# A change to a kernel

A Trainium2 kernel in raw Bass. Each change is traced through the code before it is run; then its result is given, and at the end why.

## The inputs

From the reference program:

~~~python
kernel_name = 'mk_conv_seq_d4_conv_nhwc512_r4_7338f1'
~~~

The reference program's inputs, by name, type and shape:

~~~text
x: float32 [8, 32, 32, 128]
L0_conv_gn_scale: float32 [128]
L0_conv_gn_bias: float32 [128]
L0_conv_w_qkv: float32 [128, 384]
L0_conv_w_out: float32 [128, 128]
L0_conv_b_out: float32 [128]
L1_conv_t: float32 [8]
L1_conv_gn_scale: float32 [128]
L1_conv_gn_bias: float32 [128]
L1_conv_w_qkv: float32 [128, 384]
L1_conv_b_qkv: float32 [384]
L1_conv_w_out: float32 [128, 128]
L1_conv_b_out: float32 [128]
L2_conv_ln_g: float32 [128]
L2_conv_ln_b: float32 [128]
L2_conv_Wq: float32 [128, 128]
L2_conv_bq: float32 [128]
L2_conv_Wk: float32 [128, 128]
L2_conv_bk: float32 [128]
L2_conv_Wv: float32 [128, 128]
L2_conv_bv: float32 [128]
L2_conv_Wp: float32 [128, 128]
L2_conv_bp: float32 [128]
L3_conv_gamma: float32 [128]
L3_conv_beta: float32 [128]
L3_conv_wq: float32 [128, 128]
L3_conv_bq: float32 [128]
L3_conv_wk: float32 [128, 128]
L3_conv_bk: float32 [128]
L3_conv_wv: float32 [128, 128]
L3_conv_bv: float32 [128]
L3_conv_wp: float32 [128, 128]
L3_conv_bp: float32 [128]
~~~

## The kernel

This version passes the check below. Parts that the changes do not touch are left out, as marked.

~~~python
from contextlib import ExitStack
import numpy as np
import concourse.bass as bass
from concourse import mybir
P = 128
IMAGES, TOKENS, CHANNELS = 8, 1024, 128
HEADS, HD = 8, 16
GROUP = 4
KT = TOKENS // P
HALF = TOKENS // 2
QT = KT // 2
LAYERS_WITH_HEADS = 2
HEAD_STAGES = [(0, 0), (0, 1)] + [s for i in range(IMAGES - 2) for s in ((1, i), (0, i + 2))] + [(1, 6), (1, 7)]
FULL_STAGES = [(2, 0), (2, 1)] + [s for i in range(IMAGES - 2) for s in ((3, i), (2, i + 2))] + [(3, 6), (3, 7)]
FULLS_AFTER = {4: 1, 6: 2, 8: 2, 10: 2, 12: 2, 14: 2, 15: 5}
ROUNDS_OF_STAGE = 4
STAGE_SLOTS = KT * ROUNDS_OF_STAGE
ROUNDS = ROUNDS_OF_STAGE * len(HEAD_STAGES)
SLOTS = KT * ROUNDS
TILES = GROUP * KT
PROB_RING = 3
WORK_BANKS = 3
SUMS = 8
HEAD_SCALE = float(HD) ** -0.5
FULL_SCALE = float(CHANNELS) ** -0.5
GN_EPS, LN_EPS = 1e-5, 1e-3
Q_PART = [0, 0, 1]
K_PART = [0, 1, 0]
PARTS = 2
PARTS_RING = 3
STACK = HD * len(Q_PART)
SHIFT = 2
SHIFTS = 2 * SHIFT
ROWS = P // 2
HEAD_PAIRS = HEADS // 2
F32, F32R = mybir.dt.float32, mybir.dt.float32r
ALU = mybir.AluOpType
ACT = mybir.ActivationFunctionType
AX_X = mybir.AxisListType.X
GN_STEPS, LN_STEPS = 8, 8
NO_BANK = ("stats", "apply", "lnstats0", "lnstats1", "lnapply0", "lnapply1")
SMALL = ("gn1", "gn2")
TAKEN_BY_ACT = ("in", "up", "back", "v")
PROJECTIONS = ("k0", "k1", "q0", "q1", "v0", "v1")
SPLIT = ("k0", "k1", "q0", "q1")
NORM = ("stats", "gn1", "gn2", "apply")
def half_of(name):
    return int(name[-1]) if name[-1] in "01" else 0
def kind_of(name):
    return name if name in ("gn1", "gn2") else name.rstrip("01")
class Plan:
    FIRST_TILES = 40
    def __init__(self):
        self.beats, self.head_beat, self.full_beat = [], {}, {}
        n = 0
        for g in range(len(HEAD_STAGES)):
            for s in range(STAGE_SLOTS):
                self.head_beat[g, s] = len(self.beats)
                self.beats.append(("head", STAGE_SLOTS * g + s))
            for _ in range(KT * FULLS_AFTER.get(g, 0)):
                self.full_beat[n] = len(self.beats)
                self.beats.append(("full", n))
                n += 1
        self.full_tiles = n
        self.full_index = {s: k for k, s in enumerate(FULL_STAGES)}
        self.head_index = {s: g for g, s in enumerate(HEAD_STAGES)}
        self.extra, self.available = {}, {}
        self.place_chunks()
        self.tiles = self.place_tiles()
        self.shifted = set()
        self.order = self.first()
        for b in range(len(self.beats)):
            self.order += self.beat(b)
        m = self.full_tiles // 2 - 1
        self.order += self.full_values(2 * m + 1) + [("y", m)]
        self.place_remainders()
        self.count()
    def in_pairs(self, item):
        return item[0] in ("pair", "scores", "turn") or item[0] == "chunk" and item[1] not in NO_BANK + SMALL
    def place_remainders(self):
        for n in reversed(range(len(self.order))):
            if self.order[n][0] != "chunk" or self.order[n][1] not in SPLIT:
                continue
            at, uses = n + 1, 0
            while at < len(self.order) and self.order[at][0] not in ("tile", "write"):
                uses += self.in_pairs(self.order[at])
                if uses == 2:
                    break
                at += 1
            else:
                at += at < len(self.order) and self.order[at][0] == "tile"
            self.order.insert(at, ("rest", *self.order[n][1:]))
    def put(self, beat, *items):
        self.extra.setdefault(beat, []).extend(items)
    def h(self, g, slot):
        return self.head_beat[g, 0] + slot
    def f(self, k, t):
        return self.full_beat[KT * k] + t
    def chain(self, beat, layer, image, names):
        for n in names:
            for m in n.split("+"):
                self.put(beat, ("chunk", m, layer, image))
            beat += 1
        return beat
    def project(self, beat, layer, image, names):
        end = self.chain(beat, layer, image, names)
        if layer < LAYERS_WITH_HEADS:
            g = self.head_index[layer, image]
            at = {}
            for n in names:
                for m in n.split("+"):
                    at[m] = beat
                beat += 1
            for c, n in enumerate(SPLIT):
                self.put(at[n] + 1, ("write", g, c))
                if c % 2:
                    self.put(at[n] + 2, ("read", g, n[0]))
            self.available[g] = at["q1"]
        return end
    def place_chunks(self):
        h, f, put = self.h, self.f, self.put
        one = list(PROJECTIONS)
        two = ["k0+k1+q0+q1", "v0+v1"]
        ln = ["up", "lnstats0", "lnstats1", "lnapply0", "lnapply1", "back"]
        ln_fast = ["up", "lnstats0+lnstats1", "lnapply0+lnapply1", "back"]
        last = IMAGES - 1
        for i in range(IMAGES):
            g0, g1 = self.head_index[0, i], self.head_index[1, i]
            k2, k3 = self.full_index[2, i], self.full_index[3, i]
            if i == 1:
                self.project(h(0, 1), 0, i, one)
            if i >= 2:
                at = h(g0 - 2, {2: 16, 3: 23, 4: 18}.get(i, 14))
                put(at - 3, ("load", i))
                at = self.chain(at, 0, i, ["in", "stats", "gn1", "gn2"])
                self.chain(at + (1 if i == 4 else 0), 0, i, ["apply"])
                self.project(h(g0 - 1, 1), 0, i, one)
            self.chain(h(g0, 28), 0, i, ["out0"])
            self.chain(h(g0 + 1, 4), 0, i, ["out1"])
            late = i in (0, last)
            self.chain(h(g0 + 1, 5 if i == 0 else 7), 1, i, NORM)
            if late:
                self.project(h(g1 - 1, 9 if i == 0 else 11), 1, i, one)
            elif g1 - 2 in FULLS_AFTER:
                self.project(h(g1 - 1, 0) - KT * FULLS_AFTER[g1 - 2] + 3, 1, i, ["k0", "k1", "q0", "q1", "v0+v1"])
            else:
                self.project(h(g1 - 1, 1), 1, i, one)
            self.chain(h(g1, 28), 1, i, ["out0"])
            if i == 0:
                self.chain(h(g1 + 1, 4), 1, i, ["out1"])
            else:
                put(h(g1, 31) + 1, ("chunk", "out1", 1, i))
            if i < 2:
                end = self.chain(h(2 * i + 3, 6 if i == 0 else 1), 2, i, ln)
                self.project(end + 1, 2, i, one)
            elif i < last:
                self.chain(f(k2 - 1, 1), 2, i, ln_fast)
                self.project(h(2 * i + 3, 1), 2, i, one)
            else:
                self.project(self.chain(f(k2 - 1, 1), 2, i, ln_fast), 2, i, two)
            up = ["up", *NORM]
            if i < last - 2:
                at = h(2 * i + 6, 1 if 2 * i + 6 == 14 else 13)
                self.project(self.chain(at, 3, i, up), 3, i, one)
            elif i == last - 2:
                self.project(self.chain(h(15, 13), 3, i, up), 3, i, one)
            else:
                self.project(self.chain(f(k3 - 1, 1), 3, i, ["up", "stats", "gn1+gn2", "apply"]), 3, i, two)
    def place_tiles(self):
        ready = [0] * len(HEAD_STAGES)
        for g, b in self.available.items():
            slots = self.STACK_SLOTS
            while slots > 0:
                slots -= 1 if self.beats[b][0] == "head" else 2
                b += 1
            ready[g] = b
        tiles = [(r, n) for r in range(ROUNDS) for n in range(TILES)]
        ends = len(self.beats)
        time, most, least = [0.0], [self.FIRST_TILES], [self.FIRST_TILES]
        for b, (kind, _) in enumerate(self.beats):
            time.append(time[-1] + (1.0 if kind == "head" else self.FULL_BEAT_WEIGHT))
            most.append(TILES * ROUNDS_OF_STAGE * sum(r <= b for r in ready))
            least.append(0)
        for r in range(1, ROUNDS):
            due, slots = self.head_beat[r // ROUNDS_OF_STAGE, KT * (r % ROUNDS_OF_STAGE)], self.DUE_BEFORE
            while slots > 0 and due > 0:
                due -= 1
                slots -= 1.0 if self.beats[due][0] == "head" else self.FULL_BEAT_WEIGHT
            for b in range(max(due, ready[r // ROUNDS_OF_STAGE] + 5), ends + 1):
                least[b] = max(least[b], TILES * (r + 1))
        least = [min(low, high) for low, high in zip(least, most)]
        done, at = [float(self.FIRST_TILES)], 0
        while at < ends:
            low, high, low_at, high_at, to = -1.0, 1e9, at, at, at
            while to < ends and low <= high:
                to += 1
                span = time[to] - time[at]
                if (least[to] - done[at]) / span >= low:
                    if (least[to] - done[at]) / span > high:
                        to, slope = high_at, high
                        break
                    low, low_at = (least[to] - done[at]) / span, to
                if (most[to] - done[at]) / span <= high:
                    if (most[to] - done[at]) / span < low:
                        to, slope = low_at, low
                        break
                    high, high_at = (most[to] - done[at]) / span, to
            else:
                to, slope = low_at, low
            done += [done[at] + slope * (time[b] - time[at]) for b in range(at + 1, to + 1)]
            at = to
        counts = [int(d + 1e-6) for d in done]
        at = {b: tiles[counts[b]:counts[b + 1]] for b in range(ends)}
        at[-1] = tiles[:self.FIRST_TILES]
        return at
    STACK_SLOTS = 11
    FULL_BEAT_WEIGHT = 1.6
    DUE_BEFORE = 5
    def first(self):
        order = [("load", 0), ("constants",), ("load", 1), ("merge",)]
        for i in range(2):
            order += [("chunk", n, 0, i) for n in ("in", *NORM)]
            if i == 0:
                for n in PROJECTIONS:
                    order.append(("chunk", n, 0, i))
                    if n in SPLIT:
                        order.append(("write", i, SPLIT.index(n)))
                    if n in ("k1", "q1"):
                        order.append(("read", i, n[0]))
                order.append(("biases",))
        return order + sum(self.tiles_of(-1), [])
    def tiles_of(self, b):
        groups = []
        for r, n in self.tiles.get(b, []):
            groups.append([("tile", r, n)])
            if n == 3 and r > 0 and ("shift", r - 1) not in self.shifted:
                groups[-1].append(("shift", r - 1))
                self.shifted.add(groups[-1][-1])
        for r, n in self.tiles.get(b - 1, [])[-1:]:
            if n == TILES - 1 and ("shift", r) not in self.shifted:
                groups[:1] = [(groups[0] if groups else []) + [("shift", r)]]
                self.shifted.add(("shift", r))
        return groups
    PATTERNS = {0: "PCPV", 1: "TPCPV", 2: "TPCTPV", 3: "TPCTPTV", 4: "TPCTTPTV"}
    def beat(self, b):
        kind, n = self.beats[b]
        groups, extra = self.tiles_of(b), list(self.extra.get(b, []))
        kinds = [self.beats[a][0] if 0 <= a < len(self.beats) else None for a in range(b - 2, b + 3)]
        def take(count):
            taken = sum(groups[:count], [])
            del groups[:count]
            return taken
        if kind == "head":
            r, s = n // KT, n % KT
            first, second = kinds[1] == "full", kinds[0] == "full" and kinds[1] == "head"
            own = not first and not second
            pairs = [("pair", 2 * n), ("pair", 2 * n + 1)] if own else []
            values = []
            if first:
                values.append(("y", self.beats[b - 1][1] // 2))
            elif n > 0:
                values.append(("values", n - 1))
                if s == 0:
                    values.append(("outputs", r - 1))
            if s == 3 and r % 4 in (3, 0) and r > 0 and not self.follows_full(n - 3):
                values.append(("back", r - 1))
            order = []
            for step in self.PATTERNS[min(4, len(groups))]:
                if step == "P" and pairs:
                    order.append(pairs.pop(0))
                elif step == "T" and groups:
                    order += groups.pop(0)
                elif step == "V":
                    order += values
                elif step == "C":
                    order += extra
            order += sum(groups, [])
            if kinds[3] == "full":
                m = self.beats[b + 1][1]
                order += [("scores", m), ("values", n), ("outputs", r), ("scores", m + 1)]
                groups = self.tiles_of(b + 1)
                order += take(len(groups) - 2) + [("back", r)] + take(2)
            return order
        if kinds[1] == "head":
            groups = []
        m = n // 2
        order = [("turn", n)]
        if n % 2 and kinds[0] == "full":
            order.append(("y", m - 1))
        order += take(2)
        if kinds[4] == "full":
            order.append(("scores", n + 2))
        elif "head" in kinds[3:]:
            u = self.beats[b + (1 if kinds[3] == "head" else 2)][1]
            order.append(("pair", 2 * u + (1 if kinds[3] == "head" else 0)))
        if kinds[1] == "full":
            order += self.full_values(n - 1)
        order += take(len(groups)) + extra
        if kinds[3] == "head":
            u = self.beats[b + 2][1]
            order += self.full_values(n)[:QT // 2] + [("pair", 2 * u)]
            order += self.full_values(n)[QT // 2:] + [("pair", 2 * u + 1)]
        return order
    def full_values(self, n):
        return [("pv", n // 2, QT * (n % 2) + k) for k in range(QT)]
    def follows_full(self, u):
        b = self.head_beat[u // STAGE_SLOTS, u % STAGE_SLOTS]
        return b > 0 and self.beats[b - 1][0] == "full"
    def count(self):
        self.bank, self.before, held, n = {}, {}, {}, 0
        self.use, self.takes, self.chunks = {}, {}, []
        self.gn, self.ln, self.roots, self.tile_nth = {}, {}, {}, {}
        self.pairs_before, pairs_held = {}, {}
        self.probs_before, probs_held = {}, {}
        self.outs_before, outs_held = {}, None
        self.tmp_before, tmp_held = {}, None
        ring = 0
        self.half, self.rows_first, self.upper = {}, {}, {}
        for item in self.order:
            kind = item[0]
            if kind == "tile":
                self.tile_nth[item] = len(self.tile_nth)
                rows = item[2] % 2
            if kind == "pair":
                self.rows_first[item] = 1 - rows
            if kind in ("tile", "shift") or kind == "chunk" and item[1] in SMALL:
                bank = n % WORK_BANKS
                n += 1
                self.bank[item], self.before[item] = bank, held.get(bank)
                held[bank] = item
            elif self.in_pairs(item):
                self.half[item] = ring % 2
                ring += 1
                self.pairs_before[item] = pairs_held.get(self.half[item])
                pairs_held[self.half[item]] = item
            if kind == "shift" or kind == "chunk" and item[1] not in NO_BANK:
                self.use[item] = len(self.use)
            if kind == "chunk" and item[1] in SPLIT:
                self.upper[item[1:]] = len(self.upper)
            elif kind in ("shift", "rest") or kind == "chunk" and item[1] not in NO_BANK:
                taken = ("chunk", *item[1:]) if kind == "rest" else item
                self.takes[taken] = sum(self.taker(c) == self.taker(item) for c in self.takes)
            if kind == "chunk" and item[1] == "stats":
                self.gn[item[2:]] = len(self.gn)
            if kind == "chunk" and item[1] == "lnstats0":
                self.ln[item[2:]] = len(self.ln)
            if kind == "chunk" and item[1] in ("gn2", "lnstats1"):
                self.roots[item[2:]] = len(self.roots)
        phase = []
        first = {}
        for b, (kind, n) in enumerate(self.beats):
            if kind == "head":
                phase.append(n)
                if b + 1 == len(self.beats) or self.beats[b + 1][0] == "full":
                    for u in phase:
                        first[u] = phase[0]
                    phase = []
        self.prob = {u: (u - first[u] + 2) % PROB_RING for u in first}
        for b, (kind, n) in enumerate(self.beats):
            if kind == "head":
                at = self.prob[n]
                self.probs_before["exp", n] = probs_held.get(at)
                probs_held[at] = ("values", n)
            else:
                if n % 2 == 0:
                    at = 2 - n // 2 % 2
                    self.probs_before["turn", n // 2] = probs_held.get(at)
                    probs_held[at] = ("pv", n // 2)
                if self.beats[b - 1][0] == "head":
                    start, before = n, probs_held.get(0)
                self.probs_before["f_exp", n] = before if n - start < 2 else ("turned", n - 2)
                probs_held[0] = ("turned", n)
        for item in self.order:
            if item[0] == "values" and item[1] % KT == 0:
                self.outs_before["values", item[1] // KT], outs_held = outs_held, ("outputs", item[1] // KT)
            if item[0] == "pv" and item[2] == 0:
                self.outs_before["pv", item[1]], outs_held = outs_held, ("y", item[1])
        for item in self.order:
# ... lines 379 to 387 left out
    def taker(self, item):
        return "act" if item[0] == "chunk" and kind_of(item[1]) in TAKEN_BY_ACT else "dve"
def attention_blocks(nc, x, weights, vectors, averages, out):
    plan = Plan()
    with ExitStack() as ctx:
        def sb(name, shape, dt=F32):
            return ctx.enter_context(nc.sbuf_tensor(name, shape, dt))
        def psum(name, shape, dt=F32):
            return ctx.enter_context(nc.psum_tensor(name, shape, dt))
        def sem(name):
            return ctx.enter_context(nc.semaphore(name))
# ... lines 399 to 412 left out
        k_full = sb("k_full", [P, 2, PARTS, TOKENS], F32R)
# ... lines 414 to 448 left out
        def w_of(layer, n):
            return w[:, (3 * layer + n) * P:(3 * layer + n + 1) * P]
        def w_out(layer, g=0):
            n = 12 + (2 * layer + g if layer < 2 else 2 + layer)
            return w[:, n * P:(n + 1) * P]
        def vec_of(layer, n):
            return vec[:, 5 * layer + n:5 * layer + n + 1]
        pairs = psum("pairs", [P, 2, 2, HALF])
        outs = psum("outs", [P, HALF])
        work = psum("work", [P, WORK_BANKS, HALF])
        scratch = {n: nc.dram_tensor(f"{n}_scratch", [len(Q_PART), HD, 2, HEADS, HALF], F32, kind="Internal").ap()
# ... lines 460 to 481 left out
        upper_ready = sem("upper_ready")
# ... lines 483 to 505 left out
        y_stored = [sem("y0_stored"), sem("y1_stored")]
        def taken(*chunk):
            item = chunk if chunk[0] == "shift" else ("chunk", *chunk)
            return taken_by[plan.taker(item)], plan.takes[item] + 1
        def bank_of(item):
            if item in plan.bank:
                return work[:, plan.bank[item], :]
            both = pairs[:, plan.half[item], :, :]
            return both[:, 0, :] if item[0] == "chunk" and item[1][-1] in "01" else both.rearrange("p a k -> p (a k)")
        def tiles_of(half):
            return slice(QT * half, QT * (half + 1))
        def columns_of(half):
            return slice(HALF * half, HALF * (half + 1))
        def heads_of(r):
            return GROUP // 2 * (r // 2 % 2), r % 2, r // ROUNDS_OF_STAGE % 2
        def h_of(layer, i):
            return h1[:, i % 2, :] if layer == 1 else h[:, :]
        def normed_of(layer, i):
            return tmp_columns if layer == 3 else x0[:, i % 2, :]
        def loaded_image(i):
            return y2[:, 1, :, :] if i == 1 else tmp[:, :, :]
        def image_at(tensor, i):
            return tensor[i].rearrange("(p j) c -> p j c", j=KT)
        def full_stage(n):
            return (n // KT, *FULL_STAGES[n // KT])
        def parts_of(name, layer, i):
            if layer < LAYERS_WITH_HEADS:
                both = parts[:, (4 * plan.head_index[layer, i] + SPLIT.index(name)) % PARTS_RING, :, :]
            else:
                to = q_full if name[0] == "q" else k_full
                both = to[:, plan.full_index[layer, i] % 2, :, columns_of(half_of(name))]
            return both[:, 0, :], both[:, 1, :]
        def bias_of(name, layer):
            return qbias[:, layer:layer + 1] if name[0] == "q" else vec_of(layer, 3)
        def y_done(layer, i, pairs_of_tiles):
            return f_y, QT * plan.full_index[layer, i] + pairs_of_tiles
        def tmp_free(use):
            before = plan.tmp_before[use]
            if before is None:
                return None
            if before[0] == "load":
                return taken("in", 0, before[1])
            if before[0] == "ln":
                return taken("back", 2, before[1])
            return h_ready, plan.gn[3, before[1]] + 1
        with nc.Block() as block:
            @block.sync
            def _(sp):
                def load(i):
                    if i >= 2:
                        sp.wait_ge(*tmp_free(("load", i)))
                    sp.dma_start(loaded_image(i), image_at(x, i)).then_inc(image_loaded[i % 2], 16)
                def write(g, c):
                    n, half, at = SPLIT[c][0], half_of(SPLIT[c]), (4 * g + c) % PARTS_RING
                    sp.wait_ge(*taken(SPLIT[c], *HEAD_STAGES[g]))
                    if g > 0:
                        sp.wait_ge(stacked[n], 32 * g)
                    for b, part in enumerate(K_PART if n == "k" else Q_PART):
                        to = scratch[n][b, :, half, :, :].rearrange("r h t -> h r t")
                        sp.dma_start(to, parts[:, at, part, :].bitcast(F32)).then_inc(parts_out[at], 16)
                def read(g, n):
                    to, first = (ks, 0) if n == "k" else (qs, 2)
                    if g == 0:
                        sp.wait_ge(ones_ready if n == "k" else zeros_ready, 2)
                    if g >= 2:
                        sp.wait_ge(pair_full, 2 * STAGE_SLOTS * (g - 1))
                    for c in range(4 * g + first, 4 * g + first + 2):
                        sp.wait_ge(parts_out[c % PARTS_RING], 48 * (c // PARTS_RING + 1))
                    for half in range(2):
                        rows = to[ROWS * half:ROWS * half + STACK, g % 2, :, :, :].rearrange("r a m t -> r (a m) t")
                        heads = scratch[n].rearrange("b r a (m h) t -> h (b r) (a m) t", h=2)
                        sp.dma_start(rows.bitcast(F32), heads[half]).then_inc(stacked[n], 16)
                def shift(r):
                    first, a, i = heads_of(r)
                    sp.wait_ge(*taken("shift", r))
                    for half in range(2):
                        for j in range(SHIFT):
                            at = ROWS * (half + 1) - SHIFT + j
                            row = qs[at:at + 1, i, a, first:first + GROUP // 2, :]
                            part = shift_parts[TILES // 4 * half:TILES // 4 * (half + 1), j, :]
                            sp.dma_start(row.rearrange("o h (n q) -> o (h n) q", n=QT).bitcast(F32),
                                         part.bitcast(F32)).then_inc(shift_in[r % 2], 16)
                def store(m):
                    k, layer, i = full_stage(2 * m)
                    final = k + 1 == len(FULL_STAGES)
                    if layer != 3 or m % 2 == 0 and not final:
                        return
                    tiles = slice(2 * (m % QT) - (0 if final else 2), 2 * (m % QT) + 2)
                    sp.wait_ge(f_y, m + 1)
                    sp.dma_start(image_at(out, i)[:, tiles, :], y2[:, i % 2, tiles, :]
                                 ).then_inc(y_stored[i % 2], 16)
# ... lines 597 to 623 left out
            def _(pool):
                def inverse_root(layer, i):
                    n = KT if layer == 2 else 1
                    if layer == 2:
                        pool.wait_ge(ln_step, LN_STEPS * plan.ln[layer, i] + 6)
                    else:
                        pool.wait_ge(*taken("gn2", layer, i))
                    nc.gpsimd.tensor_tensor(rstd[:, 0:n], var_eps[:, 0:n], minus_half[:, 0:n],
                                            ALU.pow).then_inc(rstd_ready, 1)
                def scale_outputs(r):
                    g, half = r // 2 % 2, r % 2
                    pool.wait_ge(o_inverse, r + 1)
                    if r >= ROUNDS_OF_STAGE:
                        pool.wait_ge(o_ready, 2 * (r // ROUNDS_OF_STAGE - 1) + half + 1)
                    inv = o_inv[:, :].unsqueeze(2).to_broadcast([P, HALF // 32, HD])
                    nc.gpsimd.tensor_tensor(o_both[:, half, :, HD * g:HD * (g + 1)], o_turn[:, :, 0:HD], inv,
                                            ALU.mult).then_inc(o_scaled, 1)
                def add_bias(layer, i):
                    if layer == 2:
                        pool.wait_ge(ln_step, LN_STEPS * (plan.ln[layer, i] + 1))
                        to = x2tok[:, :, :]
                    else:
                        pool.wait_ge(*taken("up", 3, i))
                        to = y2[:, i % 2, :, :]
                    if plan.full_index[layer, i] == 0:
                        pool.wait_ge(biases_ready, 1)
                    bias = obias_row[:, layer - 2, :].unsqueeze(1).to_broadcast([P, KT, CHANNELS])
                    nc.gpsimd.tensor_tensor(to, to, bias, ALU.add).then_inc(skip_ready, 1)
# ... lines 652 to 667 left out
            def _(act):
                def chunk(item):
# ... lines 670 to 707 left out
                    last.then_inc(taken_by["act"], 1)
                def shift(r):
                    act.wait_ge(bank_full, plan.use["shift", r] + 1)
                    if r > 0:
                        act.wait_ge(shift_in[(r - 1) % 2], 16 * SHIFTS * ((r + 1) // 2))
                    nc.scalar.copy(shift_parts[:, 0, :], bank_of(("shift", r))[0:TILES // 2, 0:P]
                                   ).then_inc(shift_hi, 1)
                def probs_free(use):
                    before = plan.probs_before[use]
                    if before is None:
                        return
                    kind, n = before
                    if kind == "values":
                        act.wait_ge(pv_done, n + 1)
                    elif kind == "turned":
                        act.wait_ge(f_turned, n + 1)
                    elif kind == "pv":
                        act.wait_ge(f_pv, n + 1)
                def exp(t):
                    u, n = t // 2, t % 2
                    if n == 0:
                        probs_free(("exp", u))
                    act.wait_ge(pair_full, t + 1)
                    nc.scalar.activation(probs[:, plan.prob[u], 2 * n:2 * n + 2, :],
                                         pairs[:, plan.half["pair", t], :, :], ACT.Exp,
                                         scale=HEAD_SCALE).then_inc(exp_done, 1)
                def full_exp(n):
                    act.wait_ge(f_max, n + 1)
                    probs_free(("f_exp", n))
                    nc.scalar.activation(p_full[:, n % 2, :], bank_of(("scores", n)), ACT.Exp,
                                         bias=neg_max1[:, n % SUMS:n % SUMS + 1],
                                         accum_out=sum1[:, n % SUMS:n % SUMS + 1]).then_inc(f_exp, 1)
                def full_copy(n):
                    act.wait_ge(f_turned, n + 1)
                    m = n // 2
                    if n % 2 == 0:
                        probs_free(("turn", m))
                    nc.scalar.copy(pT_full[m % 2][:, :, P * (n % 2):P * (n % 2 + 1)],
                                   bank_of(("turn", n)).rearrange("p (k q) -> p k q", q=P)).then_inc(f_copied, 1)
                act.wait_ge(qbias_ready, 4)
                for item in plan.order:
# ... lines 749 to 760 left out
            def _(dve):
                def chunk(item):
# ... lines 763 to 768 left out
                    if kind == "stats":
                        dve.wait_ge(*taken({0: "in", 1: "out1", 3: "up"}[layer], 0 if layer == 1 else layer, i))
                        for t in range(2):
                            nc.vector.bn_stats(stats[:, t, :], normed_of(layer, i)[:, columns_of(t)]
# ... lines 773 to 775 left out
                    elif kind == "gn1":
                        dve.wait_ge(bank_full, plan.use[item] + 1)
                        nc.vector.tensor_copy(gmean[:, :], bank_of(item)[:, 0:1]).then_inc(taken_by["dve"], 1)
                        dve.wait_ge(*taken(name, layer, i))
                        nc.vector.tensor_tensor(dev[:, :], mv[:, 0, 0:1], gmean[:, :], ALU.subtract
                                                ).then_inc(gn_step, 1)
# ... lines 782 to 800 left out
                    elif kind == "lnstats":
                        if half == 0:
                            dve.wait_ge(*taken("up", layer, i))
                        for j in range(QT * half, QT * (half + 1)):
                            last = nc.vector.bn_stats(stats[:, j, :], x2tok[:, j, :])
# ... lines 806 to 822 left out
                    elif kind == "out":
# ... lines 824 to 827 left out
                        nc.vector.scalar_tensor_tensor(x_of[:, i % 2, columns_of(half)], bank_of(item),
                                                       obias[:, layer:layer + 1], x_of[:, i % 2, columns_of(half)],
                                                       ALU.add, ALU.add).then_inc(taken_by["dve"], 1)
                def rest(name, layer, i):
                    upper, to = parts_of(name, layer, i)
                    dve.wait_ge(upper_ready, plan.upper[name, layer, i] + 1)
                    nc.vector.scalar_tensor_tensor(to, bank_of(("chunk", name, layer, i)), bias_of(name, layer),
                                                   upper.bitcast(F32), ALU.add, ALU.subtract
                                                   ).then_inc(taken_by["dve"], 1)
                def shift(r):
                    dve.wait_ge(shift_hi, r + 1)
                    nc.vector.tensor_tensor(shift_parts[:, 1, :], bank_of(("shift", r))[0:TILES // 2, 0:P],
                                            shift_parts[:, 0, :].bitcast(F32), ALU.subtract
                                            ).then_inc(taken_by["dve"], 1)
                def tile_maximum(r, n):
                    t = plan.tile_nth["tile", r, n]
                    dve.wait_ge(tile_full, t + 1)
                    column = TILES // 2 * (n % 2) + n // 2
                    nc.vector.tensor_reduce(part_max[:, r % 2, column:column + 1], bank_of(("tile", r, n)),
                                            AX_X, ALU.max, negate=True).then_inc(tile_max, 1)
                    if n == TILES - 1:
                        dve.wait_ge(tile_max, t + 1)
                        nc.vector.tensor_reduce(neg_max[:, r % 2, :],
                                                part_max[:, r % 2, :].rearrange("p (n a) -> p n a", a=2),
                                                AX_X, ALU.min).then_inc(max_ready, 1)
                def turn_outputs(r):
                    dve.wait_ge(pv_done, KT * (r + 1))
                    if r > 0:
                        dve.wait_ge(o_scaled, r)
                    nc.vector.transpose(o_turn[:, :, :].rearrange("p b c -> p (b c)"), outs[:, :]
                                        ).then_inc(o_turned, 1)
                    dve.wait_ge(o_turned, r + 1)
                    nc.vector.reciprocal(o_inv[:, :], o_turn[:, :, HD]).then_inc(o_inverse, 1)
                def turn_back(r):
                    dve.wait_ge(o_scaled, r + 1)
                    if r > ROUNDS_OF_STAGE:
                        last_out = ("out1", *HEAD_STAGES[r // ROUNDS_OF_STAGE - 1])
                        if r % 2:
                            last_out = ("out0", *HEAD_STAGES[r // ROUNDS_OF_STAGE])
                        dve.wait_ge(bank_full, plan.use["chunk", *last_out] + 1)
                    elif r % 2:
                        dve.wait_ge(bank_full, plan.use["chunk", "out0", *HEAD_STAGES[0]] + 1)
                    nc.vector.transpose(oT[:, :],
                                        o_both[:, r % 2, :, :].rearrange("p b c -> p (b c)")).then_inc(o_ready, 1)
                def full_max(n):
                    dve.wait_ge(f_scores, n + 1)
                    nc.vector.tensor_reduce(neg_max1[:, n % SUMS:n % SUMS + 1],
                                            bank_of(("scores", n)), AX_X, ALU.max, negate=True).then_inc(f_max, 1)
                def full_inverse(n):
                    dve.wait_ge(f_exp, n + 1)
                    nc.vector.reciprocal(inv1[:, n % SUMS:n % SUMS + 1], sum1[:, n % SUMS:n % SUMS + 1]
                                         ).then_inc(f_inv, 1)
# ... lines 880 to 895 left out
                def zeros(half):
                    first = ROWS * half + ROWS // 2
                    nc.vector.memset(q_stack[first:first + ROWS // 2, :].bitcast(F32), 0.0).then_inc(zeros_ready, 1)
# ... lines 899 to 905 left out
                for item in plan.order:
# ... lines 907 to 909 left out
                    elif kind == "biases":
# ... lines 911 to 914 left out
                        for layer in (2, 3):
                            nc.vector.tensor_scalar(w_of(layer, 0), w_of(layer, 0), FULL_SCALE, None, ALU.mult
                                                    ).then_inc(scaled_ready, 1)
                        for n, column in enumerate((22, 23, 14, 19)):
                            nc.vector.tensor_copy(bias_columns[:, n, :],
                                                  vec[:, column:column + 1].to_broadcast([P, P])
# ... lines 921 to 930 left out
                        nc.vector.tensor_copy(w_of(3, 2), outs[:, 2 * P:3 * P]).then_inc(products_kept, 1)
                    elif kind == "tile":
                        tile_maximum(*item[1:])
                    elif kind == "rest":
                        rest(*item[1:])
                    elif kind == "shift":
                        shift(item[1])
                    elif kind == "outputs":
                        turn_outputs(item[1])
                    elif kind == "back":
                        turn_back(item[1])
                    elif kind == "scores":
                        full_max(item[1])
                    elif kind == "turn":
                        full_inverse(item[1])
                    elif kind == "y":
                        full_output(item[1])
            @block.tensor
            def _(pe):
                def wait_for_bank(item):
                    before = plan.before[item]
                    if before is None:
                        return
                    if before[0] == "tile":
                        pe.wait_ge(tile_max, plan.tile_nth[before] + 1)
                    elif before[0] == "shift":
                        pe.wait_ge(*taken(*before))
                    else:
                        pe.wait_ge(*taken(*before[1:]))
                def turn(bank, blocks, source):
                    for n, j in enumerate(blocks):
                        last = nc.tensor.transpose(bank[:, P * n:P * (n + 1)], source(j), ident)
                    return last
                def chunk(item):
                    _, name, layer, i = item
                    if name in NO_BANK:
                        return
                    kind, half = kind_of(name), half_of(name)
                    bank = bank_of(item)
                    if name in SMALL:
                        wait_for_bank(item)
                    else:
                        wait_for_pairs(item)
                    if kind == "in":
                        pe.wait_ge(image_loaded[i % 2], 16 * (i // 2 + 1))
                        last = turn(bank, range(KT), lambda j: loaded_image(i)[:, j, :])
                    elif kind == "up" and layer == 2:
                        pe.wait_ge(*taken("out1", 1, i))
                        last = turn(bank, range(KT), lambda j: h1[:, i % 2, P * j:P * (j + 1)])
                    elif kind == "up":
                        pe.wait_ge(*y_done(2, i, QT))
                        last = turn(bank, range(KT), lambda j: y2[:, i % 2, j, :])
                    elif kind == "back":
                        pe.wait_ge(ln_step, LN_STEPS * (plan.ln[layer, i] + 1))
                        last = turn(bank, range(KT), lambda j: tmp[:, j, :])
                    elif kind == "gn1":
                        pe.wait_ge(gn_step, GN_STEPS * plan.gn[layer, i] + 3)
                        last = nc.tensor.matmul(bank[:, 0:1], group_avg[layer], mv[:, 0, 0:1],
                                                start=True, stop=True)
                    elif kind == "gn2":
                        pe.wait_ge(gn_step, GN_STEPS * plan.gn[layer, i] + 5)
                        last = nc.tensor.matmul(bank[:, 0:1], group_avg[layer], var_in[:, :],
                                                start=True, stop=True)
                    elif kind in ("q", "k", "v"):
                        if layer == 2:
                            pe.wait_ge(*taken("back", 2, i))
                        else:
                            pe.wait_ge(h_ready, plan.gn[layer, i] + 1)
                        if (layer, i) == (0, 0):
                            pe.wait_ge(weights_loaded, 16)
                        if kind == "v":
                            if (layer, i) == (2, 0):
                                pe.wait_ge(products_kept, 2)
                            for j in range(QT):
                                t = QT * half + j
                                last = nc.tensor.matmul(bank[:, P * j:P * (j + 1)],
                                                        h_of(layer, i)[:, P * t:P * (t + 1)], w_of(layer, 2),
                                                        start=True, stop=True)
                        else:
                            if (name, layer, i) == ("q0", 2, 0):
                                pe.wait_ge(scaled_ready, 2)
                            last = nc.tensor.matmul(bank, w_of(layer, "qk".index(kind)),
                                                    h_of(layer, i)[:, columns_of(half)], start=True, stop=True)
                    elif kind == "out":
                        pe.wait_ge(weights_merged, 16 * GROUP)
                        pe.wait_ge(o_ready, 2 * plan.head_index[layer, i] + half + 1)
                        last = nc.tensor.matmul(bank, w_out(layer), oT[:, :], start=True, stop=True)
                    last.then_inc(bank_full, 1)
                def shift(r):
                    wait_for_bank(("shift", r))
                    pe.wait_ge(max_ready, r + 1)
                    nc.tensor.transpose(bank_of(("shift", r))[0:TILES // 2, 0:P], neg_max[:, r % 2, :], ident
                                        ).then_inc(bank_full, 1)
                def score_tile(r, n):
                    first, a, i = heads_of(r)
                    heads, t, keys, half = first + n // (2 * KT), n // 4 % QT, n // 2 % 2, n % 2
                    rows = slice(ROWS * half, ROWS * (half + 1) - SHIFT)
                    if n == 0 and r % ROUNDS_OF_STAGE == 0:
                        for name in "kq":
                            pe.wait_ge(stacked[name], 32 * (r // ROUNDS_OF_STAGE + 1))
                    wait_for_bank(("tile", r, n))
                    nc.tensor.matmul(bank_of(("tile", r, n)), qs[rows, i, a, heads, P * t:P * (t + 1)],
                                     ks[rows, i, keys, heads, :], start=True, stop=True).then_inc(tile_full, 1)
                def wait_for_pairs(item):
                    before = plan.pairs_before[item]
                    if before is None:
                        return
                    if before[0] == "pair":
                        pe.wait_ge(exp_done, before[1] + 1)
                    elif before[0] == "scores":
                        pe.wait_ge(f_exp, before[1] + 1)
                    elif before[0] == "turn":
                        pe.wait_ge(f_copied, before[1] + 1)
                    else:
                        pe.wait_ge(*taken(*before[1:]))
                def pair(t):
                    u, n = t // 2, t % 2
                    r, key = u // KT, u % KT
                    first, a, i = heads_of(r)
                    if key == 0 and n == 0:
                        pe.wait_ge(shift_in[r % 2], 16 * SHIFTS * (r // 2 + 1))
                    wait_for_pairs(("pair", t))
                    start = plan.rows_first["pair", t]
                    for half in (start, 1 - start):
                        rows = slice(ROWS * half, ROWS * (half + 1))
                        last = nc.tensor.matmul(pairs[:, plan.half["pair", t], half, :],
                                                ks[rows, i, key // QT, first + n, P * (key % QT):P * (key % QT + 1)],
                                                qs[rows, i, a, first + n, :], start=True, stop=True)
                    last.then_inc(pair_full, 1)
                def wait_for_outs(before):
                    if before is None:
                        return
                    if before[0] == "outputs":
                        pe.wait_ge(o_turned, before[1] + 1)
                    else:
                        pe.wait_ge(f_y, before[1] + 1)
                def values(u):
                    r, key = u // KT, u % KT
                    first, a, i = heads_of(r)
                    pe.wait_ge(exp_done, 2 * (u + 1))
                    if key == 0:
                        before = plan.outs_before["values", r]
                        if r == 0:
                            pe.wait_ge(products_kept, 2)
                        wait_for_outs(before)
                    for n in range(GROUP):
                        at = (HD + 1) * (2 * first + n)
                        last = nc.tensor.matmul(outs[2 * HD * n:2 * HD * (n + 1), :],
                                                v_heads[:, i, key, at:at + 2 * HD],
                                                probs[:, plan.prob[u], n, :],
                                                start=key == 0, stop=key == KT - 1)
                    last.then_inc(pv_done, 1)
                def full_scores(n):
                    k, layer, i = full_stage(n)
                    if n % KT == 0:
                        pe.wait_ge(*taken("q1", layer, i))
                    wait_for_pairs(("scores", n))
                    queries = slice(P * (n % KT), P * (n % KT + 1))
                    products = list(zip(Q_PART, K_PART))
                    for q, key in products:
                        for half in range(2):
                            last = nc.tensor.matmul(pairs[:, plan.half["scores", n], half, :],
                                                    q_full[:, k % 2, q, queries], k_full[:, k % 2, key, columns_of(half)],
                                                    start=(q, key) == products[0], stop=(q, key) == products[-1])
                    last.then_inc(f_scores, 1)
                def full_turn(n):
                    pe.wait_ge(f_exp, n + 1)
                    wait_for_pairs(("turn", n))
                    turn(bank_of(("turn", n)), range(KT), lambda j: p_full[:, n % 2, P * j:P * (j + 1)]
                         ).then_inc(f_turned, 1)
                def full_values(m, step):
                    at, layer, i = full_stage(2 * m)
                    j = step // QT
                    if step == 0:
                        pe.wait_ge(*taken("v1", layer, i))
                        wait_for_outs(plan.outs_before["pv", m])
                    if step % QT == 0:
                        pe.wait_ge(f_copied, 2 * m + j + 1)
                    for k in range(2 * (step % QT), 2 * (step % QT) + 2):
                        last = nc.tensor.matmul(outs[:, P * j:P * (j + 1)], pT_full[m % 2][:, k, P * j:P * (j + 1)],
                                                v_full[:, at % 2, k, :], start=k == 0, stop=k == KT - 1)
                    if step == KT - 1:
                        last.then_inc(f_pv, 1)
                def biases():
# ... lines 1115 to 1132 left out
                for item in plan.order:
# ... lines 1134 to 1136 left out
                    elif kind == "biases":
                        biases()
                    elif kind == "tile":
                        score_tile(*item[1:])
                    elif kind == "shift":
                        shift(item[1])
                    elif kind == "pair":
                        pair(item[1])
                    elif kind == "values":
                        values(item[1])
                    elif kind == "scores":
                        full_scores(item[1])
                    elif kind == "turn":
                        full_turn(item[1])
                    elif kind == "pv":
                        full_values(*item[1:])
def kernel(**inputs):
# ... lines 1154 to 1158 left out
    C = CHANNELS
    def by_kind(w):
        return w.reshape(w.shape[0], HEADS, 3, HD).transpose(0, 2, 1, 3).reshape(w.shape[0], 3 * C)
    def padded(w):
        n = w.shape[1]
        rows = np.zeros((HEADS, 2 * HD, n), w.dtype)
        rows[:, :HD] = w.reshape(HEADS, HD, n)
        return rows.reshape(2, P, n).transpose(1, 0, 2).reshape(P, 2 * n)
# ... lines 1167 to 1174 left out
    vectors = np.stack([
# ... lines 1176 to 1180 left out
        axis=1)
    block8 = np.kron(np.eye(C // 8), np.full((8, 8), 1 / 8)).astype(np.float32)
    block4 = np.kron(np.eye(C // 4), np.full((4, 4), 1 / 4)).astype(np.float32)
    averages = np.concatenate([block8, block4,
                               np.eye(C, dtype=np.float32)], axis=1)
# ... lines 1186 to 1189 left out
    args = [nc.dram_tensor(n, v.shape, _mybir.dt.from_np(v.dtype), kind="ExternalInput").ap()
            for n, v in arrays.items()]
    out = nc.dram_tensor("out", (IMAGES, TOKENS, C), _mybir.dt.float32, kind="ExternalOutput").ap()
# ... lines 1193 to 1196 left out
~~~

## The check

Each version is built for the chip and then run in the instruction-level simulator with its race detector on. The run must end, and the outputs must be finite and agree with the reference within bounds. A version can fail by a data race, a semaphore race, a deadlock, NaN or inf, wrong values, a read of memory that it has not written, or a refusal by the build. The simulator fills memory that was never written with NaN and refuses most reads of bytes that still belong to an earlier tile.

## Change 1, to the kernel above

~~~diff
--- before.py
+++ after.py
@@ -43,6 +43,7 @@
 TAKEN_BY_ACT = ("in", "up", "back", "v")
 PROJECTIONS = ("k0", "k1", "q0", "q1", "v0", "v1")
 SPLIT = ("k0", "k1", "q0", "q1")
+HALVES = PROJECTIONS + ("out0", "out1")
 NORM = ("stats", "gn1", "gn2", "apply")
 def half_of(name):
     return int(name[-1]) if name[-1] in "01" else 0
@@ -68,6 +69,8 @@
         self.place_chunks()
         self.tiles = self.place_tiles()
         self.shifted = set()
+        self.narrow = {c for b, (kind, _) in enumerate(self.beats) if kind == "full"
+                       for c in self.extra.get(b, []) if c[0] == "chunk" and c[1] in HALVES}
         self.order = self.first()
         for b in range(len(self.beats)):
             self.order += self.beat(b)
@@ -76,20 +79,26 @@
         self.place_remainders()
         self.count()
     def in_pairs(self, item):
-        return item[0] in ("pair", "scores", "turn") or item[0] == "chunk" and item[1] not in NO_BANK + SMALL
+        return (item[0] in ("pair", "scores", "turn") or
+                item[0] == "chunk" and item[1] not in NO_BANK + SMALL and item not in self.narrow)
+    def in_work(self, item):
+        return (item[0] in ("tile", "shift") or item[0] == "chunk" and item[1] not in NO_BANK and
+                not self.in_pairs(item))
     def place_remainders(self):
         for n in reversed(range(len(self.order))):
-            if self.order[n][0] != "chunk" or self.order[n][1] not in SPLIT:
+            item = self.order[n]
+            if item[0] != "chunk" or item[1] not in SPLIT:
                 continue
-            at, uses = n + 1, 0
+            at, pairs, works = n + 1, 0, 0
             while at < len(self.order) and self.order[at][0] not in ("tile", "write"):
-                uses += self.in_pairs(self.order[at])
-                if uses == 2:
+                pairs += self.in_pairs(self.order[at])
+                works += self.in_work(self.order[at])
+                if pairs == 2 or works == WORK_BANKS:
                     break
                 at += 1
             else:
                 at += at < len(self.order) and self.order[at][0] == "tile"
-            self.order.insert(at, ("rest", *self.order[n][1:]))
+            self.order.insert(at, ("rest", *item[1:]))
     def put(self, beat, *items):
         self.extra.setdefault(beat, []).extend(items)
     def h(self, g, slot):
@@ -154,13 +163,13 @@
                 end = self.chain(h(2 * i + 3, 6 if i == 0 else 1), 2, i, ln)
                 self.project(end + 1, 2, i, one)
             elif i < last:
-                self.chain(f(k2 - 1, 1), 2, i, ln_fast)
-                self.project(h(2 * i + 3, 1), 2, i, one)
+                end = self.chain(f(k2 - 1, 1), 2, i, ln_fast)
+                self.project(end, 2, i, ["k0+k1", "q0+q1", "v0+v1"])
             else:
                 self.project(self.chain(f(k2 - 1, 1), 2, i, ln_fast), 2, i, two)
             up = ["up", *NORM]
             if i < last - 2:
-                at = h(2 * i + 6, 1 if 2 * i + 6 == 14 else 13)
+                at = h(6, 13) if i == 0 else h(2 * i + 5, 1)
                 self.project(self.chain(at, 3, i, up), 3, i, one)
             elif i == last - 2:
                 self.project(self.chain(h(15, 13), 3, i, up), 3, i, one)
@@ -323,7 +332,7 @@
                 rows = item[2] % 2
             if kind == "pair":
                 self.rows_first[item] = 1 - rows
-            if kind in ("tile", "shift") or kind == "chunk" and item[1] in SMALL:
+            if self.in_work(item):
                 bank = n % WORK_BANKS
                 n += 1
                 self.bank[item], self.before[item] = bank, held.get(bank)
@@ -967,7 +976,7 @@
                         return
                     kind, half = kind_of(name), half_of(name)
                     bank = bank_of(item)
-                    if name in SMALL:
+                    if item in plan.bank:
                         wait_for_bank(item)
                     else:
                         wait_for_pairs(item)
~~~

### Trace

1. The diff in order.
 - `HALVES` names the six projections and `out0`, `out1`.
 - `self.narrow` collects `HALVES` chunks in `extra` of full beats.
 - `in_pairs` drops narrow chunks; `in_work` takes tiles, shifts, SMALL and narrow chunks.
 - `place_remainders` counts `pairs` and `works`, stopping at 2 or at WORK_BANKS = 3.
 - Layer 2, images 2..6: projection moves from `h(2*i+3, 1)` to right after `back`, in full beats, as pairs of chunks.
 - Layer 3, images 1..4: the chain moves to `h(2*i+5, 1)`.
 - `count` hands a work bank to every `in_work` item.
 - PE `chunk` selects `wait_for_bank` by `item in plan.bank`.

2. Are the names ready? `self.narrow` is built after `place_chunks` filled `extra`, before `place_remainders` and `count`. `first()` and `beat()` do not call `in_pairs`. Chunk tuples are unique by name, layer and image. Closed.

3. Does a narrow chunk fit? `bank_of` returns `work[:, plan.bank[item], :]`, [128, 512] fp32, 2 KiB, one bank. q/k/out write 512 columns; v writes 4 x 128 = 512. The eight-block turns `in`, `up`, `back` need 1024 columns and are not in HALVES. `rest` and `out` read through `bank_of` too. ACT's chunk body is left out; the printed helper gives it the same region.

4. Which chunks are narrow? Full stages run after g=4 (stage 0), 6 (1,2), 8 (3,4), 10 (5,6), 12 (7,8), 14 (9,10), 15 (11..15). In a 16-beat block:
 - beat 0: `out1` of layer 1, from `h(g1,31)+1`;
 - beats 3..7, except in the block after g=14: layer 1 `k0`,`k1`,`q0`,`q1`,`v0+v1`, from `h(g1-1,0)-16+3`;
 - second stage offset 1..4 = beats 9..12: up, lnstats, lnapply, back;
 - beats 13,14,15: layer 2 `k0+k1`, `q0+q1`, `v0+v1`.
 For image 2, k2 = 3, so the chain lies in stage 2; for image 6, k2 = 11, stage 10. The one-stage block after g=4 has layer 1 at beats 3..7. After g=15 come the `two` groups of layer 2 image 7 and of layer 3.

5. Can a `rest` come after the item that reuses its bank? That would deadlock, since PE waits in `wait_for_bank` for the rest while DVE waits in `tile_maximum` for the tile. The scan breaks before the third work item, but a tile ends the scan through the `else`, which puts rest after it. Trouble needs two works already counted before a tile.
 - Beat 3, `k0`: turn (pairs 1), then a tile as first work, or scores as pairs 2. Safe.
 - Beat 13, `k0`: `k1` (works 1), turn of beat 14, tile (works 2), then rest. The banks are b, b+1, b+2. Safe. `k1`: the tile is its first work.
 - Beat 14, `q0`: `q1`, turn of beat 15, tile; the same. With no tile, the `pair` item ends it at pairs 2.
 - A lone shift group arises only when a beat has no tiles; then k0 counts `k1` and shift = 2, and the following scores or pair breaks the scan.

6. The quadruple `k0+k1+q0+q1` is the dangerous one: from `k1`, `q0` and `q1` make works 2, and a tile next would be the fatal third. Where is it placed? Layer 2 image 7 in stage 12, layer 3 image 6 in stage 13, image 7 in stage 14. All lie after head 15. `least` demands every round's tiles before its due head beat, so no tiles are left there. The items after `q1` are turn, perhaps y, then scores: pairs 2, break. From `k0`: k1, q0, then break before q1, exactly the user of k0's bank. The scenario does not occur.

7. Do counters still match? `use` follows plan order, as PE's bank_full does. `takes` counts at the rest item for SPLIT, at the chunk otherwise, as DVE and ACT act. `wait_for_bank` sends a chunk to `taken(*before[1:])`: dve for SPLIT and out, act for v. `upper_ready` orders ACT's read before DVE's, so release by the rest covers both readers. The Trainium skill's PSUM page makes any two engines on one bank and quadrant an error; here every hand-over of a work bank has a wait.

8. Layer 2 earlier: are q_full, k_full, v_full free? Image 2 has index 3, slot 1; stage 1 used slot 1 and stage 2, running, uses slot 0. PE issues the k0 chunk after stage 1's scores and pv; the tensor engine page states matmuls complete in program order, so bank_full of the chunk implies those reads ended, even without an unseen wait. Image 6, index 11: stage 9 precedes stage 10. Same.

9. Layer 3 earlier: image 1 at `h(7,1)`, index 4, slot 0; previous user stage 2 ended before head 7. `up` waits `y_done(2,1)`, stage 1, done. Image 4 at `h(13,1)` needs stage 7, after g=12, done, and slot 0 of stage 8 likewise.

10. Shared h: layer 2 image 2 fills h at beat 12 and projects through beat 15; layer 3 image 1 applies at h(7,5), projects 6..11; layer 0 image 5 has `in` at 14 and apply at 18. gn2's bank_full follows v1 on PE, so the overwrite is ordered. Layer 3 image 0 keeps h(6,13), after layer 0 image 4 projects at h(6,1..6).

11. Shared tmp: layer 2 leaves it at `back`, beat 12; layer 3 takes it at h(7,1); the load for image 5 is at h(7,11). `tmp_before` is computed partly in left-out `count` lines over the order; `tmp_free` has a wait for each kind. Stats and mv users do not interleave: layer 1's norms are in even heads at slots 7..10.

12. Does the skip count move? `up` order was L2 i+1, L3 i, L2 i+2; with L3 image 1 at head 7, between the blocks after 6 and after 8, it is the same. The skip_ready order is unchanged.

13. Weighing: no fault found. The riskiest access is the third work item after a narrow SPLIT chunk, whose bank must be released first; `works == WORK_BANKS` and the absence of tiles after head 15 close it. Left-out parts of ACT's chunk and `count` leave some doubt. The forecast is a pass.

Verdict before the run: it passes the check (chance of passing: 84 in 100).

### Result

The version failed with a data race.

~~~text
RaceCondition: Single-core race (core 0)
READ(k_full) without proper synchronization with prior op WRITE(k_full) which is DVE instruction #3245, but this READ is only synchronized with DVE instructions through #3243.
Prior Instruction I-11658 : DVE TensorScalarPtr wait:S[upper_ready]>=118 out=[dt.float32r@k_full_set+3584:[[4096, 128], [1, 512]]] in=[dt.float32@work_set+512:[[1536, 128], [1, 512]], dt.float32@vec_set+13:[[24, 128], [1, 1]], dt.float32@k_full_set+2560:[[4096, 128], [1, 512]]] op0=AluOpType.add reverse0=False op1=AluOpType.subtract reverse1=False apply_transpose=False is_tensor_scalar_addr=False is_scalar_tensor_tensor=True is_tensor_tensor_scan=False negate_second_output=False  update:S[taken_by_dve]++1
Current Instruction I-26030 :  PE Matmult out=[dt.float32@pairs_set+512:[[2048, 128], [1, 512]]] in=[dt.float32r@k_full_set+3584:[[4096, 128], [1, 512]], dt.float32r@q_full_set+2048:[[4096, 128], [1, 128]]] start_tensor_calc=False stop_tensor_calc=False tile_size=(128, 128) tile_position=(0, 0) 
~~~

## Trying a fix

PE instruction I-26030 reads `k_full_set+3584`: slot 1, lower part, second half. DVE's #3245 writes it, a `rest` of `k1` waiting for `upper_ready` 118; PE is synchronised only through #3243. `full_scores` waits for `taken("q1", ...)` alone, which presumes q1's rest comes last. `place_remainders` works backwards. In `k0+k1+q0+q1`, q1's scan ends at the scores after a turn. Now that narrow chunks count as works, q0 and k1 count only works 1 and 2, pass the rests already inserted and end at the same scores. The order becomes rest q1, q0, k1: #3243, #3244, #3245. The line `if pairs == 2 or works == WORK_BANKS:` admits this. While `full_scores` waits for `q1` alone, the rests should keep chunk order; the fix is to their placement, not a longer PE wait.

~~~diff
--- before.py
+++ after.py
@@ -91,5 +91,5 @@
                 continue
             at, pairs, works = n + 1, 0, 0
-            while at < len(self.order) and self.order[at][0] not in ("tile", "write"):
+            while at < len(self.order) and self.order[at][0] not in ("tile", "write", "rest"):
                 pairs += self.in_pairs(self.order[at])
                 works += self.in_work(self.order[at])
~~~

A scan now stops at a rest already placed, always a later chunk's, and inserts before it. The quadruple gives rests k1, q0, q1 before the scores, so the count for q1 covers all. Rests only move earlier, still behind their own chunks, so no bank release comes later; `takes` is computed from the new order. The same cure reaches layer 3's quadruples. A fault hidden behind this race, perhaps in left-out lines, remains the main risk. Chance of passing: 88 in 100.

The patched version passed the check.

The pass confirms that stopping at an earlier-inserted `rest` restores chunk order, so the one wait for `q1` covers all four; the patched version was not run on a chip. It cures the fault. Both layer 3 quadruples take the same order, and the narrow chunks and earlier projections stay. The try's "Rests only move earlier" and "no bank release comes later" are not true of `q1`: its rest was the first of the three and is now the last, so its bank is released after two more DVE instructions. All three rests still stand before the same scores item, so none has passed a use of its bank.

## Why change 1 failed

The pair belongs to layer 2, image 7, whose quadruple is issued in full tile 101, one beat before `("scores", 104)`. The rule is the message's: PE is synchronised with DVE only through the instruction whose increment reaches the awaited count. So where one such wait is all that orders the reader after four DVE writes, the awaited write has to be the last of them.

Before the change wide chunks counted as pair uses, so each scan ended at the second use after its own chunk and the rests kept the order k0, k1, q0, q1. In the failing version no semaphore held PE back until the rests of `q0` and `k1` had written, and the Trainium skill's overview says engines run independently, so a chip could read stale or half-written keys (not run).

The trace in hindsight. Step 6 picked the right quadruple, but asked only whether a bank's rest could follow its next user. It wrote "The items after `q1` are turn, perhaps y, then scores: pairs 2, break" for `q1` only. From `k1` it counted two works and only tested for a tile, and it did not scan from `q0`; both stop at the same scores item. Nor did it apply `for n in reversed(...)` together with `self.order.insert(at, ...)` to rests that share a stopping item.

Step 7 checked that `takes` follows plan order and that banks are released, but did not visit the consumer `full_scores` with its single `pe.wait_ge(*taken("q1", layer, i))`. Listing the four rests for image 7 with their counts beside that wait would have shown q0 and k1 uncovered. Step 8 looked at reuse of the `k_full` slot only for writes after old reads, and not at new reads after new writes. Step 13 then took the release of the banks for the whole question: `works == WORK_BANKS` and the absence of tiles after head 15 settle that release, but not the order of the rests. Step 11's "even heads at slots 7..10" leaves out layer 1 of image 0, whose norms start at `h(1, 5)`; this has no part in the fault.

To carry over. When a change moves where deferred writes are inserted, list their resulting order and test each consumer's single wait that assumes one of them is last. A reverse pass that inserts each one just before a shared stopping item reverses them.
